# A change to a kernel

A Trainium2 kernel in raw Bass. Each change is traced through the code before it is run; then its result is given, and at the end why.

## The inputs

From the reference program:

~~~python
kernel_name = 'mk_adj_resnorm_d1_adj_r2_fb9445'
_drawn_inputs = setup_inputs
def setup_inputs(seed: int=0):
    np.random.seed(seed)
    _w = jnp.asarray
    def _rec_inputs():
        import jax
        import jax.numpy as jnp
        _gk = jax.random.key(seed)
        x = -9.806e-05 + 1 * jax.random.normal(jax.random.fold_in(_gk, 1), (4096, 64), jnp.float32)
        _w = (1.0 + jnp.arange(4096, dtype=jnp.float32)) ** (-0.5)
        _w = _w / _w.mean()
        _pij = jnp.clip(0.000488281 * _w[:, None] * _w[None, :], 0.0, 1.0)
        _a = jax.random.uniform(jax.random.fold_in(_gk, 2), (4096, 4096)) < _pij
        adj = _a.astype(jnp.int32)
        return (x, adj)
    x, adj = _rec_inputs()
    def _L0_gnn_setup():
        import jax, jax.numpy as jnp
        import numpy as np
        ALPHA = 0.2
        NEG_BIG = -9000000000000000.0
        key = jax.random.key(seed)
        k1, k2, k3, k4, k5 = jax.random.split(key, 5)
        N, M, F_in, F_out = (4096, 4096, 64, 64)
        item_embs = jax.random.normal(k1, (N, F_in), dtype=jnp.float32)
        entity_embs = jax.random.normal(k2, (M, F_in), dtype=jnp.float32)
        adj = jax.random.randint(k3, (N, M), 0, 2, dtype=jnp.int32)
        W = jax.random.normal(k4, (F_in, F_out), dtype=jnp.float32)
        a = jax.random.normal(k5, (2 * F_out, 1), dtype=jnp.float32)
        return {'item_embs': item_embs, 'entity_embs': entity_embs, 'adj': adj, 'W': W, 'a': a}
    _L0_gnn_all = _L0_gnn_setup()
    _L0_gnn_in = {k: v for k, v in _L0_gnn_all.items() if k in ('entity_embs', 'W', 'a')}
    del _L0_gnn_all
    return {'x': x, 'adj': adj, 'L0_gnn_entity_embs': _L0_gnn_in['entity_embs'], 'L0_gnn_W': _L0_gnn_in['W'], 'L0_gnn_a': _L0_gnn_in['a']}
def setup_inputs(seed=0):
    import zlib
    import numpy as np
    out = dict(_drawn_inputs(seed))
    spreads = {}
    factors = {}
    for name, (base, spread) in spreads.items():
        noise = np.random.default_rng([zlib.crc32(name.encode()), seed]).standard_normal(out[name].shape)
        drawn = base * np.exp(spread * noise) if base else spread * noise
        out[name] = jnp.asarray(drawn.astype(out[name].dtype))
    for name, factor in factors.items():
        out[name] = (out[name] * factor).astype(out[name].dtype)
    return out
~~~

## The kernel

This version passes the check below. Parts that the changes do not touch are left out, as marked.

~~~python
import numpy as np
import concourse.bass as bass
from concourse import mybir
from contextlib import ExitStack
P = 128
N, M, F = 4096, 4096, 64
SIZES = (4, 6, 8, 8, 6)
T = max(SIZES)
NG = len(SIZES)
TILE0 = [sum(SIZES[:g]) for g in range(NG)]
NT = N // P
NB = M // P
STEPS = NG * NB
PAIRS = STEPS // 2
GROUP_PAIRS = NB // 2
# ... lines 16 to 30 stand in the diff
Q = 32
QUADS = P // Q
ALPHA = 0.2
CLEAR = 120.0
# ... lines 35 to 49 stand in the diff
    def rows(a, g):
        part = a[P * TILE0[g]:P * (TILE0[g] + SIZES[g]), :]
        return part.rearrange("(p t) m -> p t m", p=P)
    ctx = ExitStack()
    with ctx:
        def sb(name, shape, dt):
            return ctx.enter_context(nc.sbuf_tensor(name, shape, dt))
        def ps(name, shape, dt):
            return ctx.enter_context(nc.psum_tensor(name, shape, dt))
        def sem(name):
            return ctx.enter_context(nc.semaphore(name))
        raw = sb("raw", [P, RAWS, T, P * CHUNK], bf16)
# ... lines 62 to 86 stand in the diff
        qneg = sb("qneg", [P, NB], fp32)
        place = sb("place", [P, NB], fp32)
# ... lines 89 to 98 left out
        pcol = sb("pcol", [P, NT], fp32)
# ... lines 100 to 102 left out
        qmin_neg = sb("qmin_neg", [P, 1], fp32)
        qinv = sb("qinv", [P, 1], fp32)
        qstep = sb("qstep", [P, 1], fp32)
        qbase = sb("qbase", [P, 1], fp32)
        empty = sb("empty", [P, NT], fp32)
# ... lines 108 to 134 stand in the diff
        out_done = sem("out_done")
        ident_done = sem("ident_done")
        iota_done = sem("iota_done")
        stack_done = sem("stack_done")
        const_done = sem("const_done")
        wa_mm = sem("wa_mm")
        wa_done = sem("wa_done")
# ... lines 142 to 147 left out
        qg_mm = sem("qg_mm")
        qg_done = sem("qg_done")
# ... lines 150 to 159 stand in the diff
        p_all_mm = sem("p_all_mm")
        shift_step = sem("shift_step")
# ... lines 162 to 168 stand in the diff
        hist_copied = sem("hist_copied")
        spread_mm = sem("spread_mm")
        st_step = sem("st_step")
        d_done = sem("d_done")
        row_mm = sem("row_mm")
        drow_done = sem("drow_done")
        x_done = sem("x_done")
        z_done = sem("z_done")
        w_done = sem("w_done")
        w_used = sem("w_used")
        acc_free = sem("acc_free")
        turn_sums_mm = sem("turn_sums_mm")
# ... lines 181 to 196 stand in the diff
            return P * SIZES[g]
        def half(g):
            return SIZES[g] // 2
        def fourth(g):
            return -(-SIZES[g] // QUADS)
        def fourths(g):
            return [(k, t, min(fourth(g), SIZES[g] - t)) for k, t in enumerate(range(0, SIZES[g], fourth(g)))]
        def features_at(g, t):
            at = P * (t % half(g)) + F * (t // half(g))
            return slice(at, at + F)
        def made_by(s):
            if s < 0:
# ... lines 209 to 232 stand in the diff
            def load(n):
                g, c = divmod(n, NB // CHUNK)
                if n >= RAWS:
# ... lines 236 to 335 stand in the diff
                part = wts[:, i % SLOTS, 0:cols(g)]
# ... lines 337 to 382 stand in the diff
                    s = NB * g + b
                    for j in range(made_by(s - 1), made_by(s)):
# ... lines 385 to 403 stand in the diff
            dve.memset(mhalf[:, :], -0.5).then_inc(const_done, 1)
            dve.memset(code_bias[:, :], -FLOOR * LN2).then_inc(const_done, 1)
            dve.memset(ent_sb[:, :, F:FA], 1.0).then_inc(const_done, 1)
            dve.wait_ge(const_done, 1)
            dve.wait_ge(w_in, 16)
# ... lines 409 to 425 stand in the diff
                dve.wait_ge(qcol_step, 2)
                dve.tensor_reduce(qm[:, 0:1], qcol[:, :], AX.X, ALU.max).then_inc(qm_done, 1)
                dve.tensor_scalar(qneg[:, :], qcol[:, :], -1.0, None, ALU.mult).then_inc(qcol_step, 1)
                dve.wait_ge(qcol_step, 3)
                dve.tensor_reduce(qm[:, 1:2], qneg[:, :], AX.X, ALU.max).then_inc(qm_done, 1)
                dve.tensor_scalar(q_bend[:, :], qcol[:, :], ALPHA - 1, None, ALU.mult)
            def q_scale():
# ... lines 433 to 439 stand in the diff
                dve.wait_ge(qg_done, 1)
                dve.tensor_tensor(qabs[:, :], qg[:, 0:1], qg[:, 1:2], ALU.max)
                dve.tensor_tensor(qrange[:, :], qg[:, 0:1], qg[:, 1:2], ALU.add).then_inc(q_step, 1)
                dve.wait_ge(q_step, 1)
                dve.tensor_scalar(margin[:, :], qrange[:, :], 0.01, 1e-6, ALU.mult, ALU.add).then_inc(q_step, 1)
# ... lines 445 to 447 left out
                dve.tensor_tensor(qmin_neg[:, :], qg[:, 1:2], margin[:, :], ALU.add)
                dve.scalar_tensor_tensor(qrange[:, :], margin[:, :], 2.0, qrange[:, :], ALU.mult, ALU.add).then_inc(q_step, 1)
                dve.wait_ge(q_step, 4)
                dve.tensor_scalar(qstep[:, :], qrange[:, :], 1.0 / (CODES * SPAN), None, ALU.mult)
# ... lines 452 to 458 stand in the diff
                dve.wait_ge(q_step, 7)
                dve.wait_ge(iota_done, 1)
                dve.tensor_tensor(offs, place[:, :].unsqueeze(2).to_broadcast([P, NB, CODES]),
                                  steps_k[:, :].unsqueeze(1).to_broadcast([P, NB, CODES]), ALU.subtract).then_inc(offs_done, 1)
                dve.wait_ge(offs_done, 1)
                dve.tensor_scalar(offs, offs, 1.0, None, ALU.min).then_inc(offs_done, 1)
                dve.tensor_scalar(steps_key[:, :], steps_k[:, :], SPAN, None, ALU.mult)
                for c in range(2):
# ... lines 467 to 475 stand in the diff
                dve.tensor_reduce(p_all[0:1, :], misc[0:1, 320:320 + P], AX.X, ALU.max).then_inc(p_all_done, 1)
            def find_shift():
                dve.wait_ge(p_all_mm, 1)
                dve.tensor_scalar(reach[:, :], misc[:, 448:449], qg[:, 0:1], 0.0, ALU.add, ALU.max).then_inc(shift_step, 1)
                dve.tensor_scalar(shift[:, :], qg[:, 0:1], ALPHA, CLEAR, ALU.mult, ALU.add).then_inc(shift_step, 1)
# ... lines 481 to 484 left out
            def decode(g):
# ... lines 486 to 488 left out
                found = misc[:, 0:CODES * m].rearrange("p (t k) -> p t k", k=CODES)
                key_of = lambda a: a[:, 0:m, :]
                dve.wait_ge(spread_mm, g + 1)
# ... lines 492 to 502 stand in the diff
                dve.wait_ge(st_step, n + 4)
                dve.tensor_tensor(st[:, 1, 0:m], st[:, 0, 0:m], pcol[:, s], ALU.add).then_inc(st_step, 1)
                dve.wait_ge(st_step, n + 5)
                dve.tensor_scalar(st[:, 2, 0:m], st[:, 1, 0:m], 0.0, 1 - ALPHA, ALU.max, ALU.mult).then_inc(st_step, 1)
                dve.wait_ge(st_step, n + 6)
                dve.scalar_tensor_tensor(st[:, 2, 0:m], st[:, 0, 0:m], ALPHA, st[:, 2, 0:m], ALU.mult, ALU.add).then_inc(st_step, 1)
                dve.wait_ge(st_step, n + 7)
# ... lines 510 to 653 stand in the diff
            def add_hist(j):
                g, pair = divmod(j, GROUP_PAIRS)
                n = P * half(g)
# ... lines 657 to 663 stand in the diff
                    i = 2 * j + k
                    for c in range(2):
                        to = Q * (2 * c + k)
                        ins = pe.matmul(hist[to:to + Q, 0:n], codes[:, i % NB, :], mask[:, i % RING, n * c:n * c + n],
                                        start=(pair == 0), stop=(pair == GROUP_PAIRS - 1))
                ins.then_inc(hist_mm, 1)
# ... lines 670 to 675 stand in the diff
                    ins = pe.matmul(misc[:, 2 * CODES * r:2 * CODES * r + 2 * CODES], hist_sb[:, P * r:P * r + P],
                                    stack[:, :, :].rearrange("p c k -> p (c k)"), start=True, stop=True)
                ins.then_inc(spread_mm, 1)
            def make_row(g):
                pe.wait_ge(d_done, g + 1)
                for t in range(SIZES[g]):
                    ins = pe.transpose(row_ps[:, P * t:P * t + P], dcol[:, t:t + 1].to_broadcast([P, P]), ident[:, :])
                ins.then_inc(row_mm, 1)
# ... lines 684 to 694 stand in the diff
                    for f in range(2):
                        to = F * k + Q * f
                        pe.matmul(acc[0][to:to + Q, 0:n], ent_sb[:, b, Q * f:Q * f + Q], part[:, n * k:n * k + n],
# ... lines 698 to 715 left out
            def turn_back(g):
                if g + 1 < NG:
                    pe.wait_ge(sums_taken, g + 1)
                else:
                    pe.wait_ge(drow_done, NG)
# ... lines 721 to 752 stand in the diff
            for g in range(NG):
                for b in range(NB):
                    s = NB * g + b
# ... lines 756 to 761 stand in the diff
                        turn_back(g - 1)
                    if g + 1 < NG and b == SPREAD_AT:
                        spread_hist(g + 1)
                    if g + 1 < NG and b == ROW_AT:
# ... lines 766 to 777 left out
    parts = [x[P * a:P * (a + n)].reshape(P, n, F).transpose(2, 1, 0).reshape(F, P * n) for a, n in zip(TILE0, SIZES)]
    xT = np.concatenate(parts, axis=1)
    ent_blocks = ent.reshape(NB, P, F).transpose(1, 0, 2)
    turned_in = np.concatenate([ent.T, xT], axis=0)
# ... lines 782 to 791 left out
~~~

## The check

Each version is built for the chip and then run in the instruction-level simulator with its race detector on. The run must end, and the outputs must be finite and agree with the reference within bounds. A version can fail by a data race, a semaphore race, a deadlock, NaN or inf, wrong values, a read of memory that it has not written, or a refusal by the build. The simulator fills memory that was never written with NaN and refuses most reads of bytes that still belong to an earlier tile.

## Change 1, to the kernel above

~~~diff
--- before.py
+++ after.py
@@ -16,15 +16,14 @@
 CHUNK = 8
 CHUNKS = STEPS // CHUNK
 RAWS = 3
-PIECE = 4
 RING = 40
 SLOTS = 5
-XS = 3
+XS = 4
 LAG = 3
-PARTS = 6
 CODES = 32
 SPAN = 128.0
 FLOOR = 100.0
+LIFT = 40.0
 LN2 = 0.6931471805599453
 SUM_BLOCKS = 7
 FA = F + 1
@@ -35,15 +34,16 @@
 EPS = 1e-5
 ACC_AT = 3
 TURN_SUMS_AT = 6
-SUMS_AT = 7
 TURN_BACK_AT = 10
-FEATS_AT = 11
-ELU_AT = 14
+ELU_AT = 15
 HIST_COPY_AT = 27
 SPREAD_AT = 29
 DECODE_AT = 28
 ROW_AT = 31
-DROW_AT = 30
+DROW_AT = 31
+P_ROWS_AT = range(2, 23, 3)
+SUMS_AT = 23
+SUMS_TAKEN_AT = 27
 def attention_layernorm(nc, x, adj, ent_blocks, turned_in, weights_in, out):
     fp32, bf16, i32 = mybir.dt.float32, mybir.dt.bfloat16, mybir.dt.int32
     ALU, ACT, AX = mybir.AluOpType, mybir.ActivationFunctionType, mybir.AxisListType
@@ -62,25 +62,21 @@
         mask = sb("mask", [P, RING, P * T], bf16)
         pb = sb("pb", [P, N], fp32)
         ent_sb = sb("ent_sb", [P, NB, FA], fp32)
-        x_sb = sb("x_sb", [P, T, F], fp32)
+        x_sb = sb("x_sb", [P, NT, F], fp32)
         wts = sb("wts", [P, SLOTS, P * T], fp32)
         xm = sb("xm", [P, XS, P * T], bf16)
         drow = sb("drow", [P, 2, P * T], bf16)
         codes = sb("codes", [P, NB, CODES], bf16)
         ident = sb("ident", [P, P], bf16)
         w_sb = sb("w_sb", [F, 2 * F + 2], fp32)
-        a_rep = sb("a_rep", [F, 2, P], fp32)
-        p_rep = sb("p_rep", [P, P], fp32)
-        wa2_row = sb("wa2_row", [P, F], fp32)
+        wa_row = sb("wa_row", [P, 2, F], fp32)
         onesf = sb("onesf", [P, P], fp32)
         identf = sb("identf", [P, P], fp32)
         stack = sb("stack", [P, 2, CODES], fp32)
         steps_k = sb("steps_k", [P, CODES], fp32)
         steps_key = sb("steps_key", [P, CODES], fp32)
         code_bias = sb("code_bias", [P, 1], fp32)
-        hist_sb = sb("hist_sb", [P, P * T // 2], fp32)
         above = sb("above", [P, T, CODES], fp32)
-        keys = sb("keys", [P, T, CODES], fp32)
         acc_sb = sb("acc_sb", [P, P * T // 2], fp32)
         wsum_sb = sb("wsum_sb", [P, 2 * P], fp32)
         qcol = sb("qcol", [P, NB], fp32)
@@ -108,27 +104,24 @@
         st = sb("st", [P, 4, T], fp32)
         dcol = sb("dcol", [P, T], bf16)
         ent_sum = sb("ent_sum", [P, FA], fp32)
-        h = sb("h", [P, T, FA], fp32)
         e = sb("e", [P, T, F], fp32)
         y = sb("y", [P, T, F], fp32)
         total = sb("total", [P, T], fp32)
-        minus1 = sb("minus1", [P, T], fp32)
         mean = sb("mean", [P, T], fp32)
         var = sb("var", [P, T], fp32)
         rstd = sb("rstd", [P, T], fp32)
         mhalf = sb("mhalf", [P, T], fp32)
-        y_out = sb("y_out", [P, T, F], fp32)
         ent_wa2 = wts[:, 0:2, :].rearrange("p s (b f) -> p (s b) f", f=F)
         offs = wts[:, 2, 0:NB * CODES].rearrange("p (b k) -> p b k", k=CODES)
-        turned = mask[F:2 * F, RING - 8:RING, :].rearrange("p s n -> p (s n)").bitcast(fp32)
+        a_rep = wts[0:F, 4, 0:2 * P].rearrange("f (k m) -> f k m", k=2)
+        hist_sb = acc_sb
+        x_wa1 = mask[:, RING - 8:RING - 4, :].rearrange("p s n -> p (s n)").bitcast(fp32).rearrange("p (t f) -> p t f", f=F)
         pairs = [ps(f"pairs{i}", [P, 2, P * T], bf16) for i in range(2)]
         acc = [ps(f"acc{i}", [P, 512], fp32) for i in range(2)]
         hist = ps("hist", [P, 512], fp32)
         misc = ps("misc", [P, 512], fp32)
         row_ps = misc[:, :].bitcast(bf16)
-        p_bank = [acc[0], acc[1], hist]
         w_in = sem("w_in")
-        x_turned_in = [sem(f"x_turned_in{k}") for k in range(2)]
         ent_in = sem("ent_in")
         adj_in = [sem(f"adj_in{i}") for i in range(RAWS)]
         x_in = sem("x_in")
@@ -150,10 +143,9 @@
         q_step = sem("q_step")
         offs_done = sem("offs_done")
         codes_done = sem("codes_done")
+        pcol_step = sem("pcol_step")
         p_mm = sem("p_mm")
         p_rows = sem("p_rows")
-        pcol_mm = sem("pcol_mm")
-        pcol_done = sem("pcol_done")
         p_top_done = sem("p_top_done")
         p_top_mm = sem("p_top_mm")
         p_all_done = sem("p_all_done")
@@ -162,7 +154,6 @@
         bias_done = sem("bias_done")
         sum_mm = sem("sum_mm")
         sum_done = sem("sum_done")
-        clamp_done = sem("clamp_done")
         pair_mm = sem("pair_mm")
         mask_done = sem("mask_done")
         hist_mm = sem("hist_mm")
@@ -181,16 +172,12 @@
         sums_taken = sem("sums_taken")
         turn_back_mm = sem("turn_back_mm")
         feats_taken = sem("feats_taken")
-        ep_step = sem("ep_step")
+        fin_step = sem("fin_step")
         att_done = sem("att_done")
-        elu_step = sem("elu_step")
         elu_done = sem("elu_done")
+        var_done = sem("var_done")
+        rstd_done = sem("rstd_done")
         y_done = sem("y_done")
-        last_step = sem("last_step")
-        last_att_done = sem("last_att_done")
-        last_elu_done = sem("last_elu_done")
-        last_var_done = sem("last_var_done")
-        last_rstd_done = sem("last_rstd_done")
         last_done = sem("last_done")
         block = ctx.enter_context(nc.Block())
         def cols(g):
@@ -209,24 +196,18 @@
                 return GROUP_PAIRS
             first = NB - (RING - NB)
             return min(PAIRS, (s + RING) // 2 if s >= first else GROUP_PAIRS + GROUP_PAIRS * s // first)
-        def pieces_of(pair):
-            return 2 * pair // PIECE + 1
         @block.sync
         def _(sp):
             sp.dma_start(w_sb[:, :], weights_in).then_inc(w_in, 16)
             sp.dma_start(ent_sb[:, :, 0:F], ent_blocks).then_inc(ent_in, 16)
-            for k in range(2):
-                part = slice(N // 2 * k, N // 2 * (k + 1))
-                sp.dma_start(turned[:, part], turned_in[F:2 * F, part]).then_inc(x_turned_in[k], 16)
-            sp.dma_start(x_sb[:, 0:SIZES[0], :], rows(x, 0)).then_inc(x_in, 16)
+            for g in range(NG):
+                sp.dma_start(x_sb[:, TILE0[g]:TILE0[g] + SIZES[g], :], rows(x, g)).then_inc(x_in, 16)
             for g in range(NG):
                 if g < NG - 1:
                     sp.wait_ge(y_done, g + 1)
                 else:
                     sp.wait_ge(last_done, 1)
-                sp.dma_start(rows(out, g), y_out[:, 0:SIZES[g], :]).then_inc(out_done, 16)
-                if g + 1 < NG:
-                    sp.dma_start(x_sb[:, 0:SIZES[g + 1], :], rows(x, g + 1)).then_inc(x_in, 16)
+                sp.dma_start(rows(out, g), y[:, 0:SIZES[g], :]).then_inc(out_done, 16)
             sp.wait_ge(out_done, 16 * NG)
         @block.gpsimd
         def _(pool):
@@ -236,100 +217,51 @@
                     pool.wait_ge(pair_mm, (n - RAWS + 1) * CHUNK // 2)
                 pool.dma_start(raw[:, n % RAWS, 0:SIZES[g], :],
                                rows(adj, g)[:, :, P * CHUNK * c:P * CHUNK * (c + 1)]).then_inc(adj_in[n % RAWS], 16)
-            chained = [0]
-            def chain(ins):
-                chained[0] += 1
-                ins.then_inc(ep_step, 1)
-                pool.wait_ge(ep_step, chained[0])
-            def add_up(to_sum, src, n):
-                width = F // 2
-                while width:
-                    to = e[:, 0:n, 0:width] if width > 1 else to_sum[:, 0:n].unsqueeze(2)
-                    chain(pool.tensor_tensor(to, src[:, 0:n, 0:width], src[:, 0:n, width:2 * width], ALU.add))
-                    src, width = e, width // 2
-            def finish(g, part):
+            def deviation(g):
                 n = SIZES[g]
-                y_g, e_g, x_gr = y[:, 0:n, :], e[:, 0:n, :], x_sb[:, 0:n, :]
-                small = lambda a: a[:, 0:n]
-                spread = lambda a: a[:, 0:n].unsqueeze(2).to_broadcast([P, n, F])
-                if part == 0:
-                    h_g, none = h[:, 0:n, 0:F], empty[:, TILE0[g]:TILE0[g] + n]
-                    pool.wait_ge(d_done, g + 1)
-                    pool.wait_ge(sum_done, 1)
-                    chain(pool.tensor_tensor(e_g, ent_sum[:, 0:F].unsqueeze(1).to_broadcast([P, n, F]),
-                                             none.unsqueeze(2).to_broadcast([P, n, F]), ALU.mult))
-                    chain(pool.tensor_scalar(small(total), none, float(M), 0.0, ALU.mult, ALU.add))
-                    pool.wait_ge(sums_taken, g + 1)
-                    chain(pool.tensor_tensor(small(total).unsqueeze(2), small(total).unsqueeze(2), h[:, 0:n, F:FA], ALU.add))
-                    chain(pool.tensor_tensor(small(total), small(total), small(minus1), ALU.pow))
-                    pool.wait_ge(feats_taken, g + 1)
-                    chain(pool.tensor_tensor(h_g, h_g, e_g, ALU.add))
-                    pool.wait_ge(x_in, 16 * (g + 1))
-                    chain(pool.tensor_tensor(y_g, h_g, spread(total), ALU.mult))
-                    pool.tensor_tensor(y_g, y_g, x_gr, ALU.add).then_inc(att_done, 1)
-                elif part == 1:
-                    pool.wait_ge(elu_done, g + 1)
-                    chain(pool.tensor_tensor(y_g, y_g, e_g, ALU.add))
-                    chain(pool.tensor_tensor(y_g, y_g, x_gr, ALU.add))
-                elif part == 2:
-                    add_up(mean, y, n)
-                    chain(pool.tensor_scalar(small(mean), small(mean), 1.0 / F, 0.0, ALU.mult, ALU.add))
-                elif part == 3:
-                    chain(pool.tensor_tensor(y_g, y_g, spread(mean), ALU.subtract))
-                    chain(pool.tensor_tensor(e_g, y_g, y_g, ALU.mult))
-                elif part == 4:
-                    add_up(var, e, n)
-                    chain(pool.tensor_scalar(small(var), small(var), 1.0 / F, EPS, ALU.mult, ALU.add))
-                    chain(pool.tensor_tensor(small(rstd), small(var), small(mhalf), ALU.pow))
-                else:
-                    if g >= 1:
-                        pool.wait_ge(out_done, 16 * g)
-                    pool.tensor_tensor(y_out[:, 0:n, :], y_g, spread(rstd), ALU.mult).then_inc(y_done, 1)
+                pool.wait_ge(var_done, g + 1)
+                pool.tensor_tensor(rstd[:, 0:n], var[:, 0:n], mhalf[:, 0:n], ALU.pow).then_inc(rstd_done, 1)
             pool.wait_ge(w_in, 16)
             load(0)
             pool.iota(steps_k[:, :], [[1, CODES]], base=0, channel_multiplier=0,
                       allow_small_or_imprecise_dtypes=True).then_inc(iota_done, 1)
             pool.memset(ident[:, :], 0.0).then_inc(ident_done, 1)
             pool.memset(identf[:, :], 0.0).then_inc(ident_done, 1)
-            pool.memset(minus1[:, :], -1.0).then_inc(ident_done, 1)
-            pool.wait_ge(ident_done, 3)
+            pool.wait_ge(ident_done, 2)
             pool.affine_select(out=identf[:, :], in_=identf[:, :], compare_op=ALU.not_equal, fill=1.0,
                                base=0, pattern=[[-1, P]], channel_multiplier=1).then_inc(ident_done, 1)
             pool.affine_select(out=ident[:, :], in_=ident[:, :], compare_op=ALU.not_equal, fill=1.0,
                                base=0, pattern=[[-1, P]], channel_multiplier=1).then_inc(ident_done, 1)
             for n in range(1, RAWS):
                 load(n)
-            parts = []
-            for g in range(NG - 1):
-                first = (g + 1) * (NB // CHUNK) + (RING - NB) // CHUNK + RAWS + 4
-                parts += [(first + part // 2, g, part) for part in range(PARTS)]
+            deviations = 0
             for n in range(RAWS, CHUNKS):
                 load(n)
-                while parts and parts[0][0] <= n:
-                    finish(*parts.pop(0)[1:])
-            for _, g, part in parts:
-                finish(g, part)
-            n = SIZES[NG - 1]
-            pool.wait_ge(last_var_done, 1)
-            pool.tensor_tensor(rstd[:, 0:n], var[:, 0:n], mhalf[:, 0:n], ALU.pow).then_inc(last_rstd_done, 1)
+                if n == 4 * deviations + 13:
+                    deviation(deviations)
+                    deviations += 1
+            for g in range(deviations, NG):
+                deviation(g)
         @block.scalar
         def _(act):
             act.wait_ge(const_done, 2)
             act.activation(rstd[:, :], mhalf[:, :], ACT.Exp)
             def p_row(c):
                 act.wait_ge(p_mm, c + 1)
-                act.activation(pb[:, 512 * c:512 * c + 512], p_bank[c % 3][:, :], ACT.Copy,
-                               scale=1 - ALPHA).then_inc(p_rows, 1)
+                act.activation(pb[:, 512 * c:512 * c + 512], misc[:, :], ACT.Copy, scale=1 - ALPHA).then_inc(p_rows, 1)
             def store_pair(j):
                 i = 2 * j
                 act.wait_ge(pair_mm, j + 1)
                 if i >= RING:
-                    act.wait_ge(x_done, i + 2 - RING)
+                    act.wait_ge(x_done, (i - RING) // 2 + 1)
                 n = cols(i // NB)
-                act.activation(mask[:, i % RING:i % RING + 2, 0:n], pairs[j % 2][:, :, 0:n], ACT.Copy).then_inc(mask_done, 1)
+                act.activation(mask[:, i % RING:i % RING + 2, 0:n], pairs[j % 2][:, :, 0:n], ACT.Relu,
+                               scale=2.0 ** LIFT).then_inc(mask_done, 1)
             def copy_hist(g):
                 n = P * half(g)
                 act.wait_ge(hist_mm, GROUP_PAIRS * (g + 1))
+                if g >= 2:
+                    act.wait_ge(turn_back_mm, g - 1)
                 act.activation(hist_sb[:, 0:n], hist[:, 0:n], ACT.Copy).then_inc(hist_copied, 1)
             def weights(g, b):
                 i = NB * g + b
@@ -337,46 +269,33 @@
                 act.wait_ge(z_done, i + 1)
                 act.activation(part, part, ACT.Exp, bias=q_bias[:, b:b + 1]).then_inc(w_done, 1)
             def elu(g):
-                y_g, e_g = y[:, 0:SIZES[g], :], e[:, 0:SIZES[g], :]
+                e_g = e[:, 0:SIZES[g], :]
                 act.wait_ge(att_done, g + 1)
-                act.activation(e_g, y_g, ACT.Relu, scale=-1.0).then_inc(elu_step, 1)
-                act.wait_ge(elu_step, 2 * g + 1)
-                act.activation(e_g, e_g, ACT.Exp, scale=-1.0).then_inc(elu_step, 1)
-                act.activation(y_g, y_g, ACT.Relu)
-                act.wait_ge(elu_step, 2 * g + 2)
-                act.activation(e_g, e_g, ACT.Copy, bias=-1.0).then_inc(elu_done, 1)
+                act.activation(e_g, e_g, ACT.Exp).then_inc(elu_done, 1)
+            def take_row(g):
+                act.wait_ge(row_mm, g + 1)
+                if g >= 2:
+                    act.wait_ge(x_done, GROUP_PAIRS * (g - 1))
+                act.activation(drow[:, g % 2, 0:cols(g)], row_ps[:, 0:cols(g)], ACT.Copy).then_inc(drow_done, 1)
             def take_acc(g):
                 act.wait_ge(w_used, NB * (g + 1))
                 if g:
                     act.wait_ge(turn_back_mm, g)
+                act.wait_ge(spread_mm, min(g + 2, NG))
                 rows_of_sums = Q * len(fourths(g))
                 act.activation(acc_sb[:, 0:P * half(g)], acc[0][:, 0:P * half(g)], ACT.Copy)
                 act.activation(wsum_sb[0:rows_of_sums, 0:P * fourth(g)], acc[1][0:rows_of_sums, 0:P * fourth(g)],
                                ACT.Copy).then_inc(acc_free, 1)
-            def take_sums(g):
-                act.wait_ge(turn_sums_mm, g + 1)
-                if g:
-                    act.wait_ge(y_done, g)
-                for k, t, n in fourths(g):
-                    ins = act.activation(h[:, t:t + n, F:FA],
-                                         misc[:, 0:QUADS * n].rearrange("p (c k) -> p c k", k=QUADS)[:, :, k:k + 1], ACT.Copy)
-                ins.then_inc(sums_taken, 1)
-            def take_feats(g):
-                act.wait_ge(turn_back_mm, g + 1)
-                m = half(g)
-                for k in range(2):
-                    ins = act.activation(h[:, m * k:m * k + m, 0:F],
-                                         misc[:, 0:P * m].rearrange("p (t f) -> p t f", f=P)[:, :, F * k:F * k + F], ACT.Copy)
-                ins.then_inc(feats_taken, 1)
-            for c in range(8):
-                p_row(c)
-            for j in range(2):
+            for j in range(4):
                 store_pair(j)
             act.wait_ge(offs_done, 2)
             act.activation(codes[:, :, :], offs, ACT.Exp, bias=code_bias[:, :], scale=SPAN * LN2).then_inc(codes_done, 1)
-            for j in range(2, GROUP_PAIRS):
+            for j in range(4, GROUP_PAIRS):
                 store_pair(j)
+                if j == 10:
+                    p_row(0)
             copy_hist(0)
+            take_row(0)
             act.wait_ge(bias_done, 1)
             for g in range(NG):
                 for b in range(NB):
@@ -385,19 +304,17 @@
                         store_pair(j)
                     if g and b == ACC_AT:
                         take_acc(g - 1)
-                    if g and b == SUMS_AT:
-                        take_sums(g - 1)
-                    if g and b == FEATS_AT:
-                        take_feats(g - 1)
+                    if g == 0 and b in P_ROWS_AT:
+                        p_row(1 + P_ROWS_AT.index(b))
                     if g and b == ELU_AT:
                         elu(g - 1)
                     if g + 1 < NG and b == HIST_COPY_AT:
                         copy_hist(g + 1)
+                    if g + 1 < NG and b == DROW_AT:
+                        take_row(g + 1)
                     weights(g, b)
             take_acc(NG - 1)
-            act.wait_ge(last_att_done, 1)
-            e_last = e[:, 0:SIZES[NG - 1], :]
-            act.activation(e_last, e_last, ACT.Exp).then_inc(last_elu_done, 1)
+            elu(NG - 1)
         @block.vector
         def _(dve):
             dve.memset(onesf[:, :], 1.0).then_inc(const_done, 1)
@@ -409,17 +326,11 @@
             dve.tensor_tensor(a_rep[:, :, :], onesf[0:F, :].unsqueeze(1).to_broadcast([F, 2, P]),
                               w_sb[:, 2 * F:2 * F + 2].unsqueeze(2).to_broadcast([F, 2, P]), ALU.mult).then_inc(rep_done, 1)
             dve.wait_ge(wa_mm, 1)
-            dve.tensor_copy(p_rep[F:2 * F, :], acc[0][F:2 * F, 0:P]).then_inc(wa_done, 1)
-            dve.tensor_copy(wa2_row[:, :], acc[0][:, 2 * P:2 * P + F]).then_inc(wa_done, 1)
-            dve.wait_ge(wa_done, 2)
-            def clamp(k):
-                n, part = divmod(k, CHUNK // PIECE)
-                dve.wait_ge(adj_in[n % RAWS], 16 * (n // RAWS + 1))
-                piece = raw[:, n % RAWS, 0:SIZES[n // (NB // CHUNK)], P * PIECE * part:P * PIECE * (part + 1)]
-                dve.tensor_scalar(piece, piece, 1.0, 0.0, ALU.min, ALU.max).then_inc(clamp_done, 1)
+            dve.tensor_copy(wa_row[:, :, :], acc[0][:, 0:2 * F].rearrange("p (k f) -> p k f", f=F)).then_inc(wa_done, 1)
+            dve.wait_ge(wa_done, 1)
             def q_columns():
                 dve.wait_ge(ent_in, 16)
-                dve.tensor_tensor(ent_wa2[:, :, :], ent_sb[:, :, 0:F], wa2_row[:, :].unsqueeze(1).to_broadcast([P, NB, F]),
+                dve.tensor_tensor(ent_wa2[:, :, :], ent_sb[:, :, 0:F], wa_row[:, 1, :].unsqueeze(1).to_broadcast([P, NB, F]),
                                   ALU.mult).then_inc(qcol_step, 1)
                 dve.wait_ge(qcol_step, 1)
                 dve.tensor_reduce(qcol[:, :], ent_wa2[:, :, :], AX.X, ALU.add).then_inc(qcol_step, 1)
@@ -433,7 +344,7 @@
                 dve.wait_ge(qm_mm, 1)
                 dve.tensor_reduce(q_two[:, :], misc[0:2, 0:P], AX.X, ALU.max).then_inc(q_two_done, 1)
                 dve.wait_ge(q_two_done, 1)
-                dve.wait_ge(ident_done, 4)
+                dve.wait_ge(ident_done, 3)
                 dve.tensor_scalar(q_diag[:, :], identf[0:2, 0:2], q_two[:, :], None, ALU.mult).then_inc(q_diag_done, 1)
                 dve.wait_ge(qg_mm, 1)
                 dve.tensor_copy(qg[:, :], misc[:, P:P + 2]).then_inc(qg_done, 1)
@@ -452,7 +363,7 @@
                 dve.tensor_scalar(qrange[:, :], qrange[:, :], 1.0 / CODES, None, ALU.mult).then_inc(q_step, 1)
                 dve.wait_ge(q_step, 5)
                 dve.reciprocal(qinv[:, :], qrange[:, :])
-                dve.scalar_tensor_tensor(qbase[:, :], qstep[:, :], FLOOR - 127.0, qmin_neg[:, :], ALU.mult,
+                dve.scalar_tensor_tensor(qbase[:, :], qstep[:, :], FLOOR - LIFT - 127.0, qmin_neg[:, :], ALU.mult,
                                          ALU.subtract).then_inc(q_step, 1)
                 dve.wait_ge(q_step, 6)
                 dve.tensor_scalar(place[:, :], qcol[:, :], qmin_neg[:, :], qinv[:, :], ALU.add, ALU.mult).then_inc(q_step, 1)
@@ -467,9 +378,12 @@
                     dve.tensor_tensor(stack[:, c, :], identf[:, 2 * Q * c:2 * Q * c + Q], identf[:, 2 * Q * c + Q:2 * Q * c + 2 * Q],
                                       ALU.add).then_inc(stack_done, 1)
             def p_columns():
-                dve.wait_ge(pcol_mm, 1)
-                dve.tensor_copy(pcol[:, :], misc[:, 256:256 + NT]).then_inc(pcol_done, 1)
-                dve.wait_ge(pcol_done, 1)
+                dve.wait_ge(x_in, 16 * NG)
+                dve.tensor_tensor(x_wa1[:, :, :], x_sb[:, :, :], wa_row[:, 0, :].unsqueeze(1).to_broadcast([P, NT, F]),
+                                  ALU.mult).then_inc(pcol_step, 1)
+                dve.wait_ge(pcol_step, 1)
+                dve.tensor_reduce(pcol[:, :], x_wa1[:, :, :], AX.X, ALU.add).then_inc(pcol_step, 1)
+                dve.wait_ge(pcol_step, 2)
                 dve.tensor_reduce(p_top[:, :], pcol[:, :], AX.X, ALU.max).then_inc(p_top_done, 1)
             def p_highest():
                 dve.wait_ge(p_top_mm, 1)
@@ -492,11 +406,11 @@
                 dve.scalar_tensor_tensor(key_of(above), found, 0.0, steps_key[:, :].unsqueeze(1).to_broadcast([P, m, CODES]),
                                          ALU.is_gt, ALU.mult).then_inc(st_step, 1)
                 dve.wait_ge(st_step, n + 1)
-                dve.scalar_tensor_tensor(key_of(keys), found.bitcast(i32), 2.0 ** -23, key_of(above), ALU.mult,
+                dve.scalar_tensor_tensor(key_of(above), found.bitcast(i32), 2.0 ** -23, key_of(above), ALU.mult,
                                          ALU.add).then_inc(st_step, 1)
                 dve.wait_ge(st_step, n + 2)
                 dve.tensor_reduce(st[:, 3, 0:m].rearrange("p (c r) -> p r c", c=2),
-                                  key_of(keys).rearrange("p (r c) k -> p r c k", c=2), AX.X, ALU.max).then_inc(st_step, 1)
+                                  key_of(above).rearrange("p (r c) k -> p r c k", c=2), AX.X, ALU.max).then_inc(st_step, 1)
                 dve.wait_ge(st_step, n + 3)
                 dve.tensor_scalar(empty[:, s], st[:, 3, 0:m], 1.0, None, ALU.is_le)
                 dve.tensor_scalar(st[:, 0, 0:m], st[:, 3, 0:m], qstep[:, :], qbase[:, :], ALU.mult, ALU.add).then_inc(st_step, 1)
@@ -510,144 +424,166 @@
                 if g:
                     dve.wait_ge(row_mm, g)
                 dve.tensor_scalar(dcol[:, 0:m], st[:, 2, 0:m], -1.0, shift[:, :], ALU.mult, ALU.add).then_inc(d_done, 1)
-            def take_row(g):
-                dve.wait_ge(row_mm, g + 1)
-                if g >= 2:
-                    dve.wait_ge(x_done, NB * (g - 1))
-                dve.tensor_copy(drow[:, g % 2, 0:cols(g)], row_ps[:, 0:cols(g)]).then_inc(drow_done, 1)
-            def masked(i):
+            def masked(j):
+                i = 2 * j
                 g, n = i // NB, cols(i // NB)
-                dve.wait_ge(mask_done, i // 2 + 1)
+                dve.wait_ge(mask_done, j + 1)
                 dve.wait_ge(drow_done, g + 1)
                 if i >= XS:
-                    dve.wait_ge(z_done, i - XS + 1)
-                dve.tensor_tensor(xm[:, i % XS, 0:n], mask[:, i % RING, 0:n], drow[:, g % 2, 0:n], ALU.mult).then_inc(x_done, 1)
+                    dve.wait_ge(z_done, i - XS + 2)
+                dve.tensor_tensor(xm[:, i % XS:i % XS + 2, 0:n], mask[:, i % RING:i % RING + 2, 0:n],
+                                  drow[:, g % 2, 0:n].unsqueeze(1).to_broadcast([P, 2, n]), ALU.min).then_inc(x_done, 1)
             def exponents(g, b):
                 i, n = NB * g + b, cols(g)
                 if i >= SLOTS:
                     dve.wait_ge(w_used, i - SLOTS + 1)
-                dve.wait_ge(x_done, i + 1)
+                dve.wait_ge(x_done, i // 2 + 1)
                 dve.scalar_tensor_tensor(wts[:, i % SLOTS, 0:n], pb[:, P * TILE0[g]:P * TILE0[g] + n], q_bend[:, b:b + 1],
                                          xm[:, i % XS, 0:n], ALU.max, ALU.add).then_inc(z_done, 1)
-            def finish_last():
-                g, n = NG - 1, SIZES[NG - 1]
-                y_g, e_g, x_gr = y[:, 0:n, :], e[:, 0:n, :], x_sb[:, 0:n, :]
+            fin = [0]
+            def fin_wait():
+                dve.wait_ge(fin_step, fin[0])
+            def fin_inc(ins):
+                fin[0] += 1
+                ins.then_inc(fin_step, 1)
+            def totals(g, sums):
+                k, c, n = len(fourths(g)), fourth(g), SIZES[g]
+                order = lambda a: a.rearrange("p (k c) -> p k c", c=c)
+                dve.wait_ge(turn_sums_mm, g + 1)
+                ins = dve.scalar_tensor_tensor(order(total[:, 0:n]), order(empty[:, TILE0[g]:TILE0[g] + n]), float(M),
+                                               sums[:, 0:QUADS * c].rearrange("p (c k) -> p k c", k=QUADS)[:, 0:k, :],
+                                               ALU.mult, ALU.add)
+                ins.then_inc(sums_taken, 1)
+                dve.wait_ge(sums_taken, g + 1)
+                fin_inc(dve.reciprocal(total[:, 0:n], total[:, 0:n]))
+            def features(g):
+                dve.wait_ge(turn_back_mm, g + 1)
+                dve.wait_ge(sum_done, 1)
+                if g:
+                    dve.wait_ge(out_done, 16 * g)
+                for t in range(SIZES[g]):
+                    row = TILE0[g] + t
+                    ins = dve.scalar_tensor_tensor(y[:, t, :], ent_sum[:, 0:F], empty[:, row:row + 1],
+                                                   misc[:, features_at(g, t)], ALU.mult, ALU.add)
+                ins.then_inc(feats_taken, 1)
+                dve.wait_ge(feats_taken, g + 1)
+            def finish(g, part):
+                n = SIZES[g]
+                y_g, e_g, x_gr = y[:, 0:n, :], e[:, 0:n, :], x_sb[:, TILE0[g]:TILE0[g] + n, :]
                 spread = lambda a: a[:, 0:n].unsqueeze(2).to_broadcast([P, n, F])
-                chained = [0]
-                def chain(ins):
-                    chained[0] += 1
-                    ins.then_inc(last_step, 1)
-                    dve.wait_ge(last_step, chained[0])
-                dve.wait_ge(y_done, g)
-                dve.wait_ge(turn_sums_mm, g + 1)
-                for k, t0, m in fourths(g):
-                    for c in range(m):
-                        t, row, at = t0 + c, TILE0[g] + t0 + c, QUADS * c + k
-                        dve.scalar_tensor_tensor(h[:, t, F:FA], ent_sum[:, F:FA], empty[:, row:row + 1],
-                                                 hist[:, at:at + 1], ALU.mult, ALU.add)
-                dve.wait_ge(turn_back_mm, g + 1)
-                for t in range(n):
-                    row = TILE0[g] + t
-                    ins = dve.scalar_tensor_tensor(h[:, t, 0:F], ent_sum[:, 0:F], empty[:, row:row + 1],
-                                                   misc[:, features_at(g, t)], ALU.mult, ALU.add)
-                chain(ins)
-                chain(dve.reciprocal(total[:, 0:n], h[:, 0:n, F]))
-                dve.wait_ge(x_in, 16 * (g + 1))
-                chain(dve.tensor_tensor(y_g, h[:, 0:n, 0:F], spread(total), ALU.mult))
-                chain(dve.tensor_tensor(y_g, y_g, x_gr, ALU.add))
-                dve.tensor_scalar(e_g, y_g, 0.0, None, ALU.min).then_inc(last_att_done, 1)
-                chain(dve.scalar_tensor_tensor(y_g, y_g, 0.0, x_gr, ALU.max, ALU.add))
-                dve.wait_ge(last_elu_done, 1)
-                chain(dve.scalar_tensor_tensor(y_g, e_g, -1.0, y_g, ALU.add, ALU.add))
-                chain(dve.tensor_reduce(mean[:, 0:n], y_g, AX.X, ALU.add))
-                chain(dve.scalar_tensor_tensor(y_g, spread(mean), -1.0 / F, y_g, ALU.mult, ALU.add))
-                chain(dve.tensor_tensor(e_g, y_g, y_g, ALU.mult))
-                chain(dve.tensor_reduce(var[:, 0:n], e_g, AX.X, ALU.add))
-                dve.tensor_scalar(var[:, 0:n], var[:, 0:n], 1.0 / F, EPS, ALU.mult, ALU.add).then_inc(last_var_done, 1)
-                dve.wait_ge(last_rstd_done, 1)
-                dve.wait_ge(out_done, 16 * g)
-                dve.tensor_tensor(y_out[:, 0:n, :], y_g, spread(rstd), ALU.mult).then_inc(last_done, 1)
+                if part == 0:
+                    totals(g, misc if g + 1 < NG else hist)
+                elif part == 1:
+                    features(g)
+                elif part == 2:
+                    fin_wait()
+                    fin_inc(dve.tensor_tensor(y_g, y_g, spread(total), ALU.mult))
+                elif part == 3:
+                    fin_wait()
+                    fin_inc(dve.tensor_tensor(y_g, y_g, x_gr, ALU.add))
+                elif part == 4:
+                    fin_wait()
+                    dve.tensor_scalar(e_g, y_g, 0.0, None, ALU.min).then_inc(att_done, 1)
+                    fin_inc(dve.scalar_tensor_tensor(y_g, y_g, 0.0, x_gr, ALU.max, ALU.add))
+                elif part == 5:
+                    fin_wait()
+                    dve.wait_ge(elu_done, g + 1)
+                    fin_inc(dve.scalar_tensor_tensor(y_g, e_g, -1.0, y_g, ALU.add, ALU.add))
+                elif part == 6:
+                    fin_wait()
+                    fin_inc(dve.tensor_reduce(mean[:, 0:n], y_g, AX.X, ALU.add))
+                elif part == 7:
+                    fin_wait()
+                    fin_inc(dve.scalar_tensor_tensor(y_g, spread(mean), -1.0 / F, y_g, ALU.mult, ALU.add))
+                elif part == 8:
+                    fin_wait()
+                    fin_inc(dve.tensor_tensor(e_g, y_g, y_g, ALU.mult))
+                elif part == 9:
+                    fin_wait()
+                    fin_inc(dve.tensor_reduce(var[:, 0:n], e_g, AX.X, ALU.add))
+                elif part == 10:
+                    fin_wait()
+                    dve.tensor_scalar(var[:, 0:n], var[:, 0:n], 1.0 / F, EPS, ALU.mult, ALU.add).then_inc(var_done, 1)
+                else:
+                    dve.wait_ge(rstd_done, g + 1)
+                    dve.tensor_tensor(y_g, y_g, spread(rstd), ALU.mult).then_inc(
+                        y_done if g + 1 < NG else last_done, 1)
             q_columns()
             q_scale()
-            clamped = [0]
-            def clamp_to(pair):
-                while clamped[0] < min(pieces_of(pair), STEPS // PIECE):
-                    clamp(clamped[0])
-                    clamped[0] += 1
-            clamp_to(3)
             p_columns()
-            clamp_to(5)
             p_highest()
-            clamp_to(7)
             find_shift()
-            dve.wait_ge(sum_mm, 1)
-            dve.tensor_reduce(ent_sum[:, :], acc[1][:, 0:FA * SUM_BLOCKS].rearrange("p (b f) -> p f b", f=FA),
-                              AX.X, ALU.add).then_inc(sum_done, 1)
-            clamp_to(GROUP_PAIRS - 1)
             decode(0)
-            take_row(0)
-            dve.wait_ge(p_rows, 8)
+            dve.wait_ge(p_rows, 1)
             masked(0)
+            fin_at = {7: 0, 11: 1, 12: 2, 13: 3, 14: 4, 17: 5, 18: 6, 19: 7, 20: 8, 21: 9, 22: 10, 25: 11}
             for g in range(NG):
                 for b in range(NB):
                     s = NB * g + b
-                    clamp_to(made_by(s + 2))
+                    if g == 0 and b == SUMS_TAKEN_AT:
+                        dve.wait_ge(sum_mm, 1)
+                        dve.tensor_reduce(ent_sum[:, :], misc[:, 0:FA * SUM_BLOCKS].rearrange("p (b f) -> p f b", f=FA),
+                                          AX.X, ALU.add).then_inc(sum_done, 1)
+                    if g and b in fin_at:
+                        finish(g - 1, fin_at[b])
                     if g + 1 < NG and b == DECODE_AT:
                         decode(g + 1)
-                    if g + 1 < NG and b == DROW_AT:
-                        take_row(g + 1)
-                    if s + 1 < STEPS:
-                        masked(s + 1)
+                    if b % 2 and s + 1 < STEPS:
+                        if b == NB - 1:
+                            dve.wait_ge(p_rows, 8)
+                        masked(s // 2 + 1)
                     exponents(g, b)
-            finish_last()
+            for part in range(12):
+                finish(NG - 1, part)
         @block.tensor
         def _(pe):
             pe.wait_ge(w_in, 16)
             pe.wait_ge(rep_done, 1)
-            pe.matmul(acc[0][:, 0:2 * P], w_sb[:, 0:2 * F], a_rep[:, :, :].rearrange("f k m -> f (k m)"),
-                      start=True, stop=True)
-            pe.matmul(acc[0][:, 2 * P:2 * P + F], a_rep[:, 1, :], w_sb[:, 0:F], start=True, stop=True).then_inc(wa_mm, 1)
-            def p_row(c):
-                if c % 4 == 0:
-                    pe.wait_ge(x_turned_in[c // 4], 16)
-                if c >= 3:
-                    pe.wait_ge(p_rows, c - 2)
-                pe.matmul(p_bank[c % 3][:, :], p_rep[F:2 * F, :], turned[:, 512 * c:512 * c + 512],
-                          start=True, stop=True).then_inc(p_mm, 1)
+            for k in range(2):
+                ins = pe.matmul(acc[0][:, F * k:F * k + F], a_rep[:, k, :], w_sb[:, 0:F], start=True, stop=True)
+            ins.then_inc(wa_mm, 1)
             def q_highest():
                 pe.wait_ge(qm_done, 2)
-                pe.wait_ge(ident_done, 4)
+                pe.wait_ge(ident_done, 3)
                 pe.matmul(misc[0:2, 0:P], qm[:, :], identf[:, :], start=True, stop=True).then_inc(qm_mm, 1)
             def q_to_all():
                 pe.wait_ge(q_diag_done, 1)
                 pe.matmul(misc[:, P:P + 2], onesf[0:2, :], q_diag[:, :], start=True, stop=True).then_inc(qg_mm, 1)
-            def p_columns():
-                for t in range(NT):
-                    ins = pe.matmul(misc[:, 256 + t:257 + t], turned[:, P * t:P * t + P], p_rep[F:2 * F, 0:1],
-                                    start=True, stop=True)
-                ins.then_inc(pcol_mm, 1)
+            def p_row(c):
+                pe.wait_ge(pcol_step, 2)
+                if c == 0:
+                    pe.wait_ge(shift_step, 2)
+                if c == 1:
+                    pe.wait_ge(drow_done, 1)
+                if c:
+                    pe.wait_ge(p_rows, c)
+                for t in range(4):
+                    ins = pe.transpose(misc[:, P * t:P * t + P], pcol[:, 4 * c + t:4 * c + t + 1].to_broadcast([P, P]), identf[:, :])
+                ins.then_inc(p_mm, 1)
             def p_highest():
                 pe.wait_ge(p_top_done, 1)
                 pe.matmul(misc[0:1, 320:320 + P], p_top[:, :], identf[:, :], start=True, stop=True).then_inc(p_top_mm, 1)
             def p_to_all():
                 pe.wait_ge(p_all_done, 1)
                 pe.matmul(misc[:, 448:449], onesf[0:1, :], p_all[0:1, :], start=True, stop=True).then_inc(p_all_mm, 1)
-            def entity_sums():
-                pe.wait_ge(p_rows, 8)
-                pe.wait_ge(ent_in, 16)
-                pe.wait_ge(const_done, 4)
-                for b in range(0, NB, SUM_BLOCKS):
-                    k = min(SUM_BLOCKS, NB - b)
-                    ins = pe.matmul(acc[1][:, 0:FA * k], onesf[:, :], ent_sb[:, b:b + k, :].rearrange("p b f -> p (b f)"),
-                                    start=(b == 0), stop=(b + k >= NB))
-                ins.then_inc(sum_mm, 1)
+            def entity_sums(k):
+                b = SUM_BLOCKS * k
+                n = min(SUM_BLOCKS, NB - b)
+                if k == 0:
+                    pe.wait_ge(p_rows, 8)
+                    pe.wait_ge(const_done, 4)
+                ins = pe.matmul(misc[:, 0:FA * n], onesf[:, :], ent_sb[:, b:b + n, :].rearrange("p b f -> p (b f)"),
+                                start=(b == 0), stop=(b + n >= NB))
+                if b + n >= NB:
+                    ins.then_inc(sum_mm, 1)
             def turn_pair(j):
-                pe.wait_ge(clamp_done, pieces_of(j))
+                n = 2 * j // CHUNK
+                pe.wait_ge(adj_in[n % RAWS], 16 * (n // RAWS + 1))
                 if j >= 2:
                     pe.wait_ge(mask_done, j - 1)
                 for k in range(2):
                     i = 2 * j + k
-                    n, at = i // CHUNK, P * (i % CHUNK)
+                    at = P * (i % CHUNK)
                     for t in range(SIZES[i // NB]):
                         ins = pe.transpose(pairs[j % 2][:, k, P * t:P * t + P], raw[:, n % RAWS, t, at:at + P], ident[:, :])
                 ins.then_inc(pair_mm, 1)
@@ -657,7 +593,6 @@
                 pe.wait_ge(mask_done, j + 1)
                 if j == 0:
                     pe.wait_ge(codes_done, 1)
-                    pe.wait_ge(p_rows, 8)
                 if g and pair == 0:
                     pe.wait_ge(hist_copied, g)
                 for k in range(2):
@@ -670,6 +605,11 @@
             def spread_hist(g):
                 pe.wait_ge(hist_copied, g + 1)
                 pe.wait_ge(stack_done, 2)
+                if g == 0:
+                    pe.wait_ge(shift_step, 3)
+                    pe.wait_ge(p_rows, 1)
+                if g == 1:
+                    pe.wait_ge(sum_done, 1)
                 if g >= 2:
                     pe.wait_ge(feats_taken, g - 1)
                 for r in range(half(g)):
@@ -684,11 +624,8 @@
             def weigh(g, b):
                 i = NB * g + b
                 pe.wait_ge(w_done, i + 1)
-                if b == 0:
-                    if g:
-                        pe.wait_ge(acc_free, g)
-                    else:
-                        pe.wait_ge(sum_done, 1)
+                if b == 0 and g:
+                    pe.wait_ge(acc_free, g)
                 part = wts[:, i % SLOTS, :]
                 n = P * half(g)
                 for k in range(2):
@@ -721,32 +658,24 @@
                 for t in range(half(g)):
                     ins = pe.transpose(misc[:, P * t:P * t + P], acc_sb[:, P * t:P * t + P], identf[:, :])
                 ins.then_inc(turn_back_mm, 1)
-            pe.wait_ge(wa_done, 2)
-            for c in range(5):
-                p_row(c)
             q_highest()
-            for c in range(5, 7):
-                p_row(c)
             q_to_all()
-            p_row(7)
-            pe.wait_ge(ident_done, 5)
-            for j in range(4):
-                turn_pair(j)
-            p_columns()
+            pe.wait_ge(ident_done, 4)
             hists = [0]
             def hist_to(pair):
                 while hists[0] < pair:
                     add_hist(hists[0])
                     hists[0] += 1
-            for j in range(4, GROUP_PAIRS):
+            for j in range(GROUP_PAIRS):
                 turn_pair(j)
                 if j == 5:
                     p_highest()
                 if j == 7:
                     p_to_all()
-                if j == 6:
-                    entity_sums()
-                hist_to(j - 1)
+                if j == 9:
+                    p_row(0)
+                if j >= 4:
+                    hist_to(j - 1)
             hist_to(GROUP_PAIRS)
             spread_hist(0)
             make_row(0)
@@ -756,6 +685,10 @@
                     for j in range(made_by(s - 1), made_by(s)):
                         turn_pair(j)
                     hist_to(made_by(s - 2))
+                    if g == 0 and b in P_ROWS_AT:
+                        p_row(1 + P_ROWS_AT.index(b))
+                    if g == 0 and 0 <= b - SUMS_AT < -(-NB // SUM_BLOCKS):
+                        entity_sums(b - SUMS_AT)
                     if g and b == TURN_SUMS_AT:
                         turn_sums(g - 1)
                     if g and b == TURN_BACK_AT:
~~~

### Trace

1. Hunks in order.
- Constants: XS 3→4, LIFT=40, new schedule points (P_ROWS_AT, SUMS_AT, SUMS_TAKEN_AT, ELU_AT, DROW_AT).
- SBUF: `x_sb` holds all 32 tiles; `wa_row` is new; `p_rep`, `keys`, `h`, `minus1` and `y_out` go. `a_rep` becomes wts slot 4, `hist_sb` becomes `acc_sb`, `x_wa1` becomes mask slots 32..35.
- Semaphores: `pcol_step`, `fin_step`, `var_done`, `rstd_done` added; several dropped.
- SP: five x loads first; output DMA from `y`.
- Pool: only loads, constants and `deviation`.
- ACT: lifted Relu in `store_pair`, `p_row` from misc, `take_row`, new waits in `copy_hist` and `take_acc`.
- DVE: clamp gone, `p_columns` from x, paired `masked` with min, `finish` in 12 parts for every group.
- PE: p rows by transpose into misc; entity sums in misc, spread over b=23..27.

2. Space. Growth is 6144 (`x_sb`) + 2048 (`xm`) + 256 (`wa_row`) = 8448 B. Removed: 1024+512+2048+1024+2080+32+2048 = 8768 B. The total falls.

3. Lift. The mask is 0 or 2^40, exact in bf16. `min(mask, drow)` gives drow or 0 if 0 ≤ drow < 2^40; drow is `shift` minus the row's estimated maximum, with CLEAR=120 inside `shift`. Codes reach 2^28, times 2^40, times 4096 gives 2^80, finite in fp32. Key = 127 + log2(found) + 128k grows by 40, and `FLOOR - LIFT - 127.0` in `qbase` takes 40 off. At k=0 the place is positive, so the key is about 67 or more against the `is_le 1.0` test for empty. Values agree.

4. wa. Matmul k gives every row sum_f a[f,k]·w_sb[f,j], the earlier `wa2_row` product for k=1 and the `p_rep` vector for k=0. `a_rep` in slot 4 is read before `wa_mm`, which DVE awaits long before exponents(0,4) rewrites it.

5. `x_wa1`: 4 slots × 1024 bf16 = 2048 fp32 = 32×64. Who next writes slots 32..35? Pair 16: made_by(1)=16, made_by(2)=17, so at s=2. ACT has by then passed `act.wait_ge(row_mm, 1)`, which follows `d_done`, which follows DVE's wait for pcol_step 2. Ordered. `x_in` has five DMAs in flight, but its only wait is for all 80.

6. p rows. The transpose puts pcol[p,4c+t] at column 512c+128t+p; `rows` gives x the row order p·size+t, and mask columns are 128t+p. They match. Group 0 needs tiles 0..3, p_rows 1; group 1 starts at tile 4, and `dve.wait_ge(p_rows, 8)` at b=31 covers it. fp32 input goes to fp32 PSUM, a legal transpose.

7. misc bank, in sequence. p_row(0) waits shift_step 2, after DVE's read of column 448. spread_hist(0) waits `p_rows` 1, ACT's read. make_row(0) waits d_done, after decode's reads. p_row(1) waits drow_done 1; p_row(c) waits p_rows c; p_row(7) is at b=20. entity_sums(0) waits p_rows 8 and starts at b=23; the five pieces end at b=27 with no other misc write between. Pieces 1..4 run start=False on columns whose bits are set, the last covering 260 columns. spread_hist(1) waits sum_done. The third shift_step increment, awaited by spread_hist(0), would lie in left-out lines; three steps for `shift` fit the two visible plus a combination, but that is not shown.

8. misc later. PE weigh(g,0) waits acc_free g, which ACT gives after take_row(g), so turn_sums(g-1) at b=6 is past ACT's row read; its own waits are left out. turn_back waits sums_taken. spread_hist(G≥2) waits feats_taken G-1. Last turn_back waits only drow_done 5: does it overwrite features(3)'s input? features(3) runs at group 4, b=11, and waits for its own completion; PE reaches turn_back(4) after w_done 160, which follows later DVE exponents. Closed.

9. `acc_sb` shared. copy_hist(G) at group G-1, b=27 waits turn_back_mm G-1, exactly turn_back(G-2), its previous reader. copy_hist(1): the reader is spread_hist(0), already past through row_mm 1. take_acc(g) waits spread_mm min(g+2,5), the spread of copy_hist(g+1). Is that a cycle? spread is at b=29 of group g and take_acc at b=3 of the next group. No cycle.

10. Start-up liveness. turn_pair(5) needs mask_done 4; ACT stores four pairs before waiting for offs. p_highest at j=5, p_to_all at 7 and p_row(0) after j=9 meet DVE's p_columns, p_highest and find_shift in the same order. ACT p_row(0) comes after store_pair(10), whose pair PE turns after p_row(0). spread_hist(0), decode(0), make_row(0), take_row(0), masked(0) form a line.

11. Rings. masked(j) reuses xm slots of i-4 and i-3: `z_done ≥ i-2` is the count after i-3. At s odd, i=s+1 needs s-1 and DVE has issued s. Exponents wait x_done i//2+1. store_pair needs x_done (i-40)//2+1, the pair 20 earlier; at s=26, pair 32 needs 13 and 14 exist. masked(16) at s=31 needs drow_done 2: ACT's take_row(1) at b=31 precedes weights(0,31) and needs row_mm 2, behind DVE's d_done 2, and z_done 31, already issued. PE spread at b=29 lies within the same lag as before. DVE at b=27 waits sum_mm, which PE reaches with w_done no higher than 27. turn_pair now waits the adj semaphore directly; load(n) reuses raw after pair_mm 4(n-2), the pairs of chunk n-3.

12. finish. totals: sizes 4, 6, 8 give (k,c) = (4,1), (3,2), (4,2); both operands are [P,k,c], one PSUM input. Column QUADS·c+k matches the old reads. `sums_taken` is awaited before the reciprocal, `fin_wait` before parts 2 to 10, `rstd_done` before part 11. features wait out_done 16g before rewriting `y`; one output DMA is in flight at a time, since the next needs features. att_done at b=14, ACT elu at 15, DVE part 5 at 17: no cycle. ACT edits `e` in place, and the next DVE read waits elu_done.

13. Pool. load(13) waits pair_mm 44, reached at s=48; deviation(0) then waits var_done at s=54; part 11 wants rstd at s=57. Meanwhile load(14) feeds pair 56, turned at s=72. n=17: pair_mm 60 at s=80, var_done at 86, wanted at 89. load(19) needs pair_mm 68, about s=96; deviations 2..4 follow, before s=121. `var` and `rstd` reuse is closed by rstd_done and var_done.

14. ident_done is now four increments; `identf` is the third and issued before `ident`, both after waiting for 2. PE waits 4 before the turning transposes. Removed waits (wa_done 2, clamp_done, x_turned_in) go with their producers.

15. The riskiest access is the shared `acc_sb`, closed by waits, among them `act.wait_ge(turn_back_mm, g - 1)` with `act.wait_ge(spread_mm, min(g + 2, NG))`. No fault was found in the printed lines; the left-out third shift_step increment and turn_sums waits remain the doubt. Forecast: it passes.

Verdict before the run: it passes the check (chance of passing: 86 in 100).

### Result

The version passed the check. It also gave the right result on a Trainium2 chip.

## Why change 1 passed

A near version deadlocked:

~~~text
DeadlockException: Deadlock detected!
simulate(): machine quiescent with 14 timeline(s) still parked — deadlock:
  Core 0: DVE is stuck at I-1880 (TensorScalarPtr, kernel.py:496): elu_done (Sem155) is 4 and must be >= 5. Everything found on this core that adds to it has run; ACT I-711 (Activation, kernel.py:277) is the last in program order.
  Core 0: ACT is stuck at I-752 (Activation, kernel.py:322): last_att_done (Sem160) is 0 and must be >= 1. Nothing found on this core adds to it.
  Core 0: PE is stuck at I-5049 (EventSemaphore, just
~~~

From that version to this one:

~~~diff
--- before.py
+++ after.py
@@ -179,7 +179,4 @@
         rstd_done = sem("rstd_done")
         y_done = sem("y_done")
-        last_step = sem("last_step")
-        last_att_done = sem("last_att_done")
-        last_elu_done = sem("last_elu_done")
         last_done = sem("last_done")
         block = ctx.enter_context(nc.Block())
@@ -318,7 +315,5 @@
                     weights(g, b)
             take_acc(NG - 1)
-            act.wait_ge(last_att_done, 1)
-            e_last = e[:, 0:SIZES[NG - 1], :]
-            act.activation(e_last, e_last, ACT.Exp).then_inc(last_elu_done, 1)
+            elu(NG - 1)
         @block.vector
         def _(dve):
~~~

The easiest place to break was the last group's ELU handshake. DVE now runs `finish` for every group. For g=4, part 4 increments `att_done` to 5, and part 5 executes `dve.wait_ge(elu_done, g + 1)`, which needs 5. Groups 0 to 3 get their ACT half inside the loop through `elu(g - 1)` at `b == ELU_AT`. Group 4 has no later group, so its ACT half can only be the tail line `elu(NG - 1)`, which waits `att_done` 5 and increments `elu_done` to 5.

The near version kept the old tail there: `act.wait_ge(last_att_done, 1)` and an `Exp` that increments `last_elu_done`. Its message matches exactly: DVE parked with `elu_done` at 4 and needing 5, ACT parked on `last_att_done` at 0, and "Nothing found on this core adds to it". The old producer went with `finish_last`, but the consumer stayed. The PE part of the message is cut off.

The deciding rule comes from the code and the message: a `wait_ge` for a count that the semaphore's increments never reach never passes, and an engine's in-order queue stops behind it. The shared `acc_sb` has the `turn_back_mm` and `spread_mm` waits; removing those is not run.

The trace in hindsight. The forecast was right. No step traced the ELU handshake in the group 4 tail: step 12 closed the handshake with "ACT elu at 15, DVE part 5 at 17", which covers only groups 0 to 3, so the point where the near version broke stayed unchecked.

Step 13 is false: "pair 56, turned at s=72". `made_by(72)` is 56, so the last pair turned is 55; pair 56 comes at s=74. Also false there: "deviations 2..4 follow, before s=121". Only group 2's is due by then; `var_done` comes at s=150 for group 3 and after the loop for group 4. The ordering conclusion survives.

Step 7's third `shift_step` increment and step 8's `turn_sums` waits rested on left-out lines; the pass settles both in the simulator.

To carry over. When a special last-iteration path is folded into the general one, check on every engine that the tail after the loop signals and awaits, for the last index, the same semaphores that the other engines await and signal, and that no wait remains on a semaphore whose producer was deleted.
